# A change to a kernel

A Trainium2 kernel in Tile for eight cores. Each change is traced through the code before it is run; then its result is given, and at the end why.

## The inputs

From the reference program:

~~~python
kernel_name = 'mk_perceiver_d1_seqx_r2_32679e'
~~~

The reference program's inputs, by name, type and shape, before any split over the cores:

~~~text
x: bfloat16 [8, 128, 512]
ctx_1024: bfloat16 [8, 2048, 512]
L0_xattn_wq: bfloat16 [512, 512]
L0_xattn_bq: bfloat16 [512]
L0_xattn_wk: bfloat16 [512, 512]
L0_xattn_bk: bfloat16 [512]
L0_xattn_wv: bfloat16 [512, 512]
L0_xattn_bv: bfloat16 [512]
L0_xattn_wo: bfloat16 [512, 512]
L0_xattn_bo: bfloat16 [512]
L0_attn_Wq: bfloat16 [1024, 512]
L0_attn_Wk: bfloat16 [1024, 512]
L0_attn_Wv: bfloat16 [1024, 512]
L0_attn_Wo: bfloat16 [512, 1024]
L0_attn_lq1: bfloat16 [16, 32]
L0_attn_lk1: bfloat16 [16, 32]
L0_attn_lq2: bfloat16 [16, 32]
L0_attn_lk2: bfloat16 [16, 32]
L0_attn_rms_scale: bfloat16 [64]
L0_ffn_gate_w: bfloat16 [512, 8]
L0_ffn_gate_b: bfloat16 [8]
L0_ffn_expert_w: bfloat16 [8, 512, 512]
L0_ffn_expert_b: bfloat16 [8, 512]
~~~

## The kernel

This version passes the check below.

~~~python
from concourse import mybir
import concourse.bass as bass
from concourse.masks import make_identity
FP = mybir.dt.float32
BF = mybir.dt.bfloat16
AF = mybir.ActivationFunctionType
ALU = mybir.AluOpType
AX = mybir.AxisListType
ET = mybir.EngineType
CORES = ("core_a", "core_b", "hbm")
def input_shard_spec():
    return {"x": (CORES, None, None), "ctx_1024": (CORES, None, None)}
def kernel(tc, ins, outs):
    nc = tc.nc
    with tc.tile_pool(name="sb", bufs=1) as sb, tc.tile_pool(name="rot", bufs=2) as rot, \
            tc.tile_pool(name="ps", bufs=1, space=bass.MemoryType.PSUM) as ps:
        with tc.manual_schedule(engines={ET.PE, ET.DVE, ET.Activation, ET.Pool}):
            fin = compute(tc, nc, ins, sb, rot, ps)
        every = sb.tile([128, 2, 8, 256], BF, name="every", tag="PT2")
        with tc.collective(replica_groups=[list(range(8))], shared_outs=[every[:]], sems=2) as cc:
            for i in range(2):
                cc.remote_dma_broadcast_einops(every[:, i], fin[i][:], remote_sem=cc.sems[i], repeat="R p f -> S p R f")
            for i in range(2):
                cc.wait_inc(cc.sems[i], 16, acquire=[every[:, i]])
                nc.sync.dma_start(out=outs[0][:, :, i * 256:(i + 1) * 256].rearrange("r p f -> p r f"), in_=every[:, i])
def compute(tc, nc, ins, sb, rot, ps):
    x_d = ins["x"][0]
    ctx_d = ins["ctx_1024"][0]
    D, NCH = 512, 4
    SC = 32.0 ** -0.5
    V_, A_, G_, mm = nc.vector, nc.scalar, nc.gpsimd, nc.tensor.matmul
    def wtile(shape=(128, 512), dt=FP):
        return ps.tile(list(shape), dt, name="w", tag="w", bufs=2)
    def stile(shape=(128, 512), dt=FP):
        return ps.tile(list(shape), dt, name="s", tag="s", bufs=5)
    def otile(shape=(128, 512), dt=FP):
        return ps.tile(list(shape), dt, name="o", tag="o", bufs=1)
    def hslice(i):
        return slice(i * 256, (i + 1) * 256)
    def load_T(name, src, pieces=1):
        rows, cols = src.shape
        t = sb.tile([128, cols // 128, rows], BF, name=name, tag=name)
        r = rows // pieces
        for i in range(pieces):
            nc.sync.dma_start_transpose(out=t[:, :, i * r:(i + 1) * r], in_=src[i * r:(i + 1) * r, :])
        return t
    zz = sb.tile([128, 512], BF, name="zz")
    V_.memset(zz[:], 0.0)
    x_sb = sb.tile([128, D], BF, name="x_sb")
    A_.dma_start(out=x_sb[:], in_=x_d)
    A_.preload_act_table_set("natural_log_exp_and_others")
    bqk = sb.tile([128, 2, 4], BF, name="bqk")
    wk_d = ins["L0_xattn_wk"]
    wkT = sb.tile([128, 4, 512], BF, name="wkT")
    nc.sync.dma_start_transpose(out=wkT[:, :, 0:256], in_=wk_d[0:256, :])
    cT = [load_T("cT0", ctx_d[0:512, :])]
    with nc.allow_non_contiguous_dma(reason="small bias"):
        nc.sync.dma_start(out=bqk[:, 1], in_=ins["L0_xattn_bk"].rearrange("(m p) -> p m", p=128))
        nc.sync.dma_start_transpose(out=wkT[:, :, 256:512], in_=wk_d[256:512, :])
        wvT = load_T("wvT", ins["L0_xattn_wv"][:, :])
        wqT = load_T("wqT", ins["L0_xattn_wq"][:, :])
        nc.sync.dma_start(out=bqk[:, 0], in_=ins["L0_xattn_bq"].rearrange("(m p) -> p m", p=128))
    for c in range(1, NCH):
        cT.append(load_T(f"cT{c}", ctx_d[c * 512:(c + 1) * 512, :]))
    woT = load_T("woT", ins["L0_xattn_wo"][:, :])
    aqT = load_T("aqT", ins["L0_attn_Wq"][:, :])
    akT = load_T("akT", ins["L0_attn_Wk"][:, :])
    avT = load_T("avT", ins["L0_attn_Wv"][:, :])
    aoT = load_T("aoT", ins["L0_attn_Wo"][:, :])
    ident = sb.tile([128, 128], BF, name="ident")
    make_identity(nc, ident[:])
    V = [sb.tile([128, 16, 33], BF, name=f"V{i}") for i in range(16)]
    for i in range(16):
        G_.memset(V[i][:, :, 32:33], 1.0)
    maskn = sb.tile([128, 4, 128], BF, name="maskn")
    G_.memset(maskn[:], 0.0)
    G_.affine_select(out=maskn[:], in_=maskn[:], pattern=[[0, 4], [1, 128]], compare_op=ALU.is_ge,
                     fill=-30000.0, base=0, channel_multiplier=-1)
    maskf = maskn[:].rearrange("p a b -> p (a b)")
    bo_r = sb.tile([1, D], BF, name="bo_r")
    G_.dma_start(out=bo_r[:], in_=ins["L0_xattn_bo"].rearrange("(o d) -> o d", o=1))
    bv_bc = sb.tile([128, D], BF, name="bv_bc")
    G_.dma_start(out=bv_bc[:], in_=ins["L0_xattn_bv"].rearrange("(o d) -> o d", o=1).broadcast_to([128, D]))
    lq = []
    for n in ("lq1", "lk1", "lq2", "lk2"):
        t = sb.tile([1, 16, 32], BF, name=n)
        G_.dma_start(out=t[:], in_=ins["L0_attn_" + n].rearrange("(o h) d -> o h d", o=1))
        lq.append(t)
    identn = sb.tile([128, 128], BF, name="identn")
    G_.tensor_scalar(identn[:], ident[:], -1.0, None, op0=ALU.mult)
    gb_r = sb.tile([1, 8], BF, name="gb_r")
    G_.dma_start(out=gb_r[:], in_=ins["L0_ffn_gate_b"].rearrange("(o d) -> o d", o=1))
    gw = sb.tile([128, 4, 8], BF, name="gw")
    G_.dma_start(out=gw[:], in_=ins["L0_ffn_gate_w"].rearrange("(k p) e -> p k e", p=128))
    eb = sb.tile([8, D], BF, name="eb")
    G_.dma_start(out=eb[:], in_=ins["L0_ffn_expert_b"][:, :])
    rs = sb.tile([128, 1], BF, name="rs")
    for i in range(2):
        G_.dma_start(out=rs[i * 64:(i + 1) * 64], in_=ins["L0_attn_rms_scale"].rearrange("(p o) -> p o", o=1))
    pr = []
    for a, b in ((0, 1), (2, 3)):
        t = rot.tile([1, 16, 32], FP, name="pr", tag="t2")
        G_.tensor_tensor(out=t[:], in0=lq[a][:], in1=lq[b][:], op=ALU.mult)
        pr.append(t)
    eps = sb.tile([128, 1], FP, name="eps")
    V_.memset(eps[:], 1e-5)
    ones1 = sb.tile([1, 128], FP, name="ones1")
    V_.memset(ones1[:], 1.0)
    ones1b = sb.tile([1, 128], BF, name="ones1b")
    V_.memset(ones1b[:], 1.0)
    onec = sb.tile([128, 1], BF, name="onec")
    V_.memset(onec[:], 1.0)
    def warm(s, n):
        for _ in range(n):
            mm(s[:], lhsT=zz[:, 0:128], rhs=zz[:], start=True, stop=False, skip_group_check=True)
    def fill_mask(s):
        mm(s[:], lhsT=ident[:], rhs=maskf, start=True, stop=False, skip_group_check=True)
    def ln_stats(parts, name):
        st = sb.tile([128, len(parts), 6], FP, name=name + "st")
        mv = sb.tile([128, 2], FP, name=name + "mv")
        rstd = sb.tile([128, 1], FP, name=name + "rs")
        for i, p in enumerate(parts):
            V_.bn_stats(out=st[:, i], in_=p)
        V_.bn_aggr(out=mv[:], in_=st[:])
        A_.activation(rstd[:], mv[:, 1:2], AF.Ln, bias=eps[:], scale=1.0)
        A_.activation(rstd[:], rstd[:], AF.Exp, scale=-0.5)
        return mv, rstd
    def ln_apply_T(parts, mv, rstd, name):
        h = sb.tile([128, 512], BF, name=name + "h", tag="lnh")
        hT = sb.tile([128, 4, 128], BF, name=name + "hT", tag="lnhT")
        xc = sb.tile([128, 256], FP, name=name + "xc", tag="lnxc")
        nmr = sb.tile([128, 1], FP, name=name + "nmr")
        V_.tensor_scalar(xc[:], parts[0], mv[:, 0:1], None, op0=ALU.subtract)
        V_.scalar_tensor_tensor(out=nmr[:], in0=mv[:, 0:1], scalar=-1.0, in1=rstd[:], op0=ALU.mult, op1=ALU.mult)
        V_.tensor_scalar(h[:, hslice(0)], xc[:], rstd[:], None, op0=ALU.mult)
        A_.activation(h[:, hslice(1)], parts[1], AF.Identity, bias=nmr[:], scale=rstd[:])
        for i in range(2):
            p = (otile, stile)[i]((128, 2, 128), BF)
            for k in range(2):
                kk = i * 2 + k
                nc.tensor.transpose(p[:, k], h[:, kk * 128:(kk + 1) * 128], ident[:])
            V_.tensor_copy(hT[:, 2 * i:2 * i + 2], p[:])
        return hT
    warm(stile(), 9)
    qT = sb.tile([128, 4, 128], BF, name="qT")
    KT = [[sb.tile([128, 512], BF, name=f"KT{c}_{m}") for m in range(4)] for c in range(NCH)]
    PTc = [sb.tile([128, 16, 4, 128], BF, name=f"PT{c}", tag=f"PT{c}") for c in range(NCH)]
    bqkf = sb.tile([128, 2, 4], FP, name="bqkf")
    def K_mm(g):
        c, m = divmod(g, 4)
        kp = stile() if g < 2 else wtile()
        for k in range(4):
            mm(kp[:], lhsT=wkT[:, k, m * 128:(m + 1) * 128], rhs=cT[c][:, k], start=(k == 0), stop=(k == 3))
        return kp
    def K_unit(g, kp=None):
        c, m = divmod(g, 4)
        kp = kp or K_mm(g)
        if g < 4:
            A_.activation(KT[c][m][:], kp[:], AF.Identity, bias=bqkf[:, 1, m:m + 1])
        else:
            V_.tensor_scalar(KT[c][m][:], kp[:], bqkf[:, 1, m:m + 1], None, op0=ALU.add)
    def V_unit(kt):
        c, t = divmod(kt, 4)
        vp = wtile()
        for k in range(4):
            mm(vp[:], lhsT=cT[c][:, k, t * 128:(t + 1) * 128], rhs=wvT[:, k], start=(k == 0), stop=(k == 3))
        V_.tensor_tensor(out=V[kt][:, :, 0:32], in0=vp[:].rearrange("p (h d) -> p h d", d=32),
                         in1=bv_bc[:].rearrange("p (h d) -> p h d", d=32), op=ALU.add)
    def S_batch(g):
        c, m = divmod(g, 4)
        s = [stile() for _ in range(4)]
        for t in range(4):
            for j in range(4):
                r = slice(32 * j, 32 * j + 32)
                mm(s[j][:, t * 128:(t + 1) * 128], lhsT=KT[c][m][r, t * 128:(t + 1) * 128],
                   rhs=qT[r, m], start=True, stop=True)
        for j in range(4):
            A_.activation(PTc[c][:, m * 4 + j], s[j][:].rearrange("p (a b) -> p a b", b=128), AF.Exp, scale=SC)
    O = [None, None]
    okf = sb.tile([128, 64], BF, name="okf")
    okv = sb.tile([128, 64], FP, name="okv")
    okc = sb.tile([128, 64], FP, name="okc")
    rl = okv[:, 0:16].unsqueeze(2)
    def clamp(a, b):
        G_.tensor_scalar(okc[:, a:b], okv[:, a:b], 2.0 ** -60, 2.0 ** 60, op0=ALU.max, op1=ALU.min)
    def PV_unit(kt, g=0, heads=range(8)):
        c, t = divmod(kt, 4)
        if O[g] is None:
            O[g] = (otile, stile)[g]()
        for hh in heads:
            h = g * 8 + hh
            mm(O[g][:, hh * 33:(hh + 1) * 33], lhsT=PTc[c][:, h, t], rhs=V[kt][:, h],
               start=(kt == 0 and hh == 0), stop=(kt == 15), skip_group_check=True)
    mv, rstd = ln_stats([x_sb[:]], "ln1")
    kp01 = [K_mm(0), K_mm(1)]
    h1T = ln_apply_T([x_sb[:, hslice(0)], x_sb[:, hslice(1)]], mv, rstd, "ln1")
    V_.tensor_copy(bqkf[:, 1], bqk[:, 1])
    K_unit(0, kp01[0])
    K_unit(1, kp01[1])
    K_unit(2)
    K_unit(3)
    V_unit(0)
    V_.tensor_copy(bqkf[:, 0], bqk[:, 0])
    qp = stile((128, 4, 128))
    for m in range(4):
        for k in range(4):
            mm(qp[:, m], lhsT=wqT[:, k, m * 128:(m + 1) * 128], rhs=h1T[:, k], start=(k == 0), stop=(k == 3))
    V_.tensor_tensor(out=qT[:], in0=qp[:], in1=bqkf[:, 0].unsqueeze(2).broadcast_to([128, 4, 128]), op=ALU.add)
    V_unit(1)
    plan = ["V2 V3", "K4 V4", "K5 V5", "K6 V6", "K7 V7", "K8 V8", "K9 P0 P1 P2", "K10 V9", "K11 V10", "K12 V11",
            "K13 P3 P4 P5", "K14 V12", "K15 V13", "V14 P6 P7 P8", "V15 P9 P10 P11", ""]
    for g in range(16):
        S_batch(g)
        for u in plan[g].split():
            {"K": K_unit, "V": V_unit, "P": PV_unit}[u[0]](int(u[1:]))
        if g == 6:
            sm = [sb.tile([1, 16], FP, name=f"sm{i}") for i in range(2)]
            ex = [sb.tile([1, 16], FP, name=f"ex{i}") for i in range(2)]
            V_.reduce_sum(out=sm[0][:], in_=pr[0][:], axis=AX.X)
        if g == 7:
            V_.reduce_sum(out=sm[1][:], in_=pr[1][:], axis=AX.X)
        if g == 9:
            for i in range(2):
                A_.activation(ex[i][:], sm[i][:], AF.Exp)
        if g == 10:
            rsf = sb.tile([128, 1], FP, name="rsf")
            V_.tensor_scalar(rsf[:], rs[:], 1.0 - 0.8, None, op0=ALU.mult)
            lam1 = sb.tile([1, 2, 16], FP, name="lam1")
            V_.scalar_tensor_tensor(out=lam1[:, 0], in0=ex[0][:], scalar=0.8, in1=ex[1][:], op0=ALU.add, op1=ALU.subtract)
            V_.scalar_tensor_tensor(out=lam1[:, 1], in0=lam1[:, 0], scalar=-1.0, in1=lam1[:, 0], op0=ALU.mult, op1=ALU.max)
            V_.tensor_scalar(lam1[:, 1], lam1[:, 1], 1.0, None, op0=ALU.add)
            V_.reciprocal(lam1[:, 1], lam1[:, 1])
    ewt = [sb.tile([128, 4, 4, 512], BF, name=f"ew{i}", tag=f"PT{i}") for i in range(2)]
    ew = [ewt[e // 4][:, e % 4] for e in range(8)]
    for e in range(8):
        nc.sync.dma_start(out=ew[e], in_=ins["L0_ffn_expert_w"][e].rearrange("(k p) d -> p k d", p=128))
    co = sb.tile([128, 16, 32], BF, name="co")
    cof = co[:].rearrange("p h d -> p (h d)")
    coT = sb.tile([128, 4, 128], BF, name="coT")
    xw = [wtile((128, 256)) for _ in range(2)]
    def resid(i):
        mm(xw[i][:], lhsT=ident[:], rhs=x_sb[:, hslice(i)], start=True, stop=False, skip_group_check=True)
        mm(xw[i][:], lhsT=ones1b[:], rhs=bo_r[:, hslice(i)], start=False, stop=False, skip_group_check=True)
    def norm(g):
        og = O[g][:, 0:264].rearrange("p (h d) -> p h d", d=33)
        hs = slice(g * 8, g * 8 + 8)
        V_.reciprocal(rl[:, hs], og[:, :, 32:33])
        V_.tensor_tensor(out=co[:, hs], in0=og[:, :, 0:32], in1=rl[:, hs].broadcast_to([128, 8, 32]), op=ALU.mult)
    def tr(g):
        p = otile((128, 2, 128), BF)
        for k in range(2):
            kk = g * 2 + k
            nc.tensor.transpose(p[:, k], cof[:, kk * 128:(kk + 1) * 128], ident[:])
        V_.tensor_copy(coT[:, 2 * g:2 * g + 2], p[:])
    def wo(hg, i):
        mm(xw[i][:], lhsT=coT[:, hg], rhs=woT[:, hg, hslice(i)], start=False, stop=(hg == 3), skip_group_check=True)
    for kt in range(8):
        PV_unit(kt, 1)
    for kt in range(12, 16):
        PV_unit(kt, 0)
    norm(0)
    for kt in range(8, 12):
        PV_unit(kt, 1)
    for kt in range(12, 16):
        PV_unit(kt, 1, range(4))
    tr(0)
    for kt in range(12, 16):
        PV_unit(kt, 1, range(4, 8))
    norm(1)
    clamp(0, 16)
    resid(0)
    resid(1)
    lam2 = sb.tile([128, 2, 16], FP, name="lam2")
    lps = stile((128, 2, 16))
    mm(lps[:], lhsT=ones1[:], rhs=lam1[:], start=True, stop=True)
    A_.activation(lam2[:], lps[:], AF.Copy)
    lam, la = lam2[:, 0], lam2[:, 1]
    tr(1)
    S2 = [stile() for _ in range(4)]
    for i in range(2):
        wo(0, i)
        wo(1, i)
    for i in range(2):
        wo(2, i)
        wo(3, i)
    xwa = [p[:] for p in xw]
    mv, rstd = ln_stats(xwa, "ln2")
    for j in (0, 1, 2, 3, 0, 1, 2, 3):
        fill_mask(S2[j])
    h2T = ln_apply_T(xwa, mv, rstd, "ln2")
    x1h = sb.tile([128, D], BF, name="x1h")
    x1l = sb.tile([128, D], BF, name="x1l")
    for i in range(2):
        A_.activation(x1h[:, hslice(i)], xw[i][:], AF.Copy)
        V_.tensor_tensor(out=x1l[:, hslice(i)], in0=xw[i][:], in1=x1h[:, hslice(i)], op=ALU.subtract)
    aq = sb.tile([128, 8, 128], BF, name="aq")
    ak = sb.tile([128, 8, 128], BF, name="ak")
    V2 = sb.tile([128, 1024], BF, name="V2")
    P2 = sb.tile([128, 8, 4, 128], BF, name="P2", tag="PT3")
    def qk_unit(half, dst, w, pt, eng):
        p = pt((128, 4, 128))
        for kh in range(2):
            for mi in range(4):
                m = half * 4 + mi
                for k in range(2 * kh, 2 * kh + 2):
                    mm(p[:, mi], lhsT=w[:, k, m * 128:(m + 1) * 128], rhs=h2T[:, k],
                       start=(k == 0 and mi == 0), stop=(k == 3), skip_group_check=True)
        if eng is A_:
            A_.activation(dst[:, half * 4:half * 4 + 4], p[:], AF.Copy)
        else:
            V_.tensor_copy(dst[:, half * 4:half * 4 + 4], p[:])
    def v_unit(half, pt):
        p = pt()
        for k in range(4):
            mm(p[:], lhsT=h2T[:, k], rhs=avT[:, k, half * 512:(half + 1) * 512], start=(k == 0), stop=(k == 3))
        V_.tensor_tensor(out=V2[:, half * 512:(half + 1) * 512].rearrange("p (h d) -> p h d", d=64),
                         in0=p[:].rearrange("p (h d) -> p h d", d=64),
                         in1=la[:, half * 8:half * 8 + 8].unsqueeze(2).broadcast_to([128, 8, 64]), op=ALU.mult)
    def s2_unit(half, S):
        for mi in range(4):
            for j in range(4):
                r = slice(32 * j, 32 * j + 32)
                m = half * 4 + mi
                mm(S[j][:, mi * 128:(mi + 1) * 128], lhsT=ak[r, m], rhs=aq[r, m], start=False, stop=(mi == 3), skip_group_check=True)
        for j in (1, 3, 0, 2):
            A_.activation(P2[:, half * 4 + j], S[j][:].rearrange("p (a b) -> p a b", b=128), AF.Exp, scale=SC)
    oc = sb.tile([128, 16, 64], BF, name="oc")
    ocf = oc[:].rearrange("p h d -> p (h d)")
    ocT = sb.tile([128, 8, 128], BF, name="ocT")
    yw = None
    post = [None, None]
    def pv2(half):
        hs = slice(half * 8, half * 8 + 8)
        Lp = [wtile((128, 8)) for _ in range(2)]
        Oh = [(otile if half == 0 and i == 0 else stile)() for i in range(2)]
        r2 = sb.tile([128, 8], FP, name=f"r2{half}")
        l1s = sb.tile([128, 8], FP, name=f"l1s{half}")
        t2 = rot.tile([128, 512], BF, name="t2", tag="t2b")
        for comp in (1, 0):
            for j in (comp, comp + 2):
                for mi in range(4):
                    hl = 2 * mi + j // 2
                    mm(Lp[comp][:, hl:hl + 1], lhsT=P2[:, half * 4 + j, mi], rhs=onec[:],
                       start=(j < 2 and mi == 0), stop=True, skip_group_check=True)
            if comp == 1:
                ks = slice(16 + half * 16, 24 + half * 16)
                V_.reciprocal(okv[:, ks], Lp[1][:])
                V_.tensor_tensor(out=r2[:], in0=okv[:, ks], in1=lam[:, hs], op=ALU.mult)
            else:
                V_.tensor_tensor(out=r2[:], in0=r2[:], in1=Lp[0][:], op=ALU.mult)
                A_.activation(okv[:, half * 16 + 24:half * 16 + 32], Lp[0][:], AF.Copy)
                V_.tensor_tensor(out=l1s[:], in0=Lp[0][:], in1=la[:, hs], op=ALU.mult)
                G_.tensor_tensor(out=l1s[:], in0=l1s[:], in1=l1s[:], op=ALU.mult)
                clamp(16 + half * 16, 32 + half * 16)
            for j in (comp, comp + 2):
                for mi in range(4):
                    hl = 2 * mi + j // 2
                    h = half * 8 + hl
                    mm(Oh[comp][:, hl * 64:(hl + 1) * 64], lhsT=P2[:, half * 4 + j, mi], rhs=V2[:, h * 64:(h + 1) * 64],
                       start=(j < 2 and mi == 0), stop=(comp == 1), skip_group_check=True)
        V_.tensor_tensor(out=t2[:].rearrange("p (h d) -> p h d", d=64), in0=Oh[1][:].rearrange("p (h d) -> p h d", d=64),
                         in1=r2[:].unsqueeze(2).broadcast_to([128, 8, 64]), op=ALU.mult)
        sq = rot.tile([128, 8, 64], BF, name="sq", tag="sq")
        post[half] = (Oh[0], t2, sq, l1s)
    def sub2(half):
        o, t2, sq, l1s = post[half]
        mm(o[:], lhsT=identn[:], rhs=t2[:], start=False, stop=True, skip_group_check=True)
        A_.activation(sq[:], o[:].rearrange("p (h d) -> p h d", d=64), AF.Square)
    def rms2(half):
        o, t2, sq, l1s = post[half]
        ss = okv[:, 48 + half * 8:56 + half * 8]
        V_.reduce_sum(out=ss, in_=sq[:], axis=AX.X)
        V_.scalar_tensor_tensor(out=ss, in0=l1s[:], scalar=64e-5, in1=ss, op0=ALU.mult, op1=ALU.add)
        rr = sb.tile([128, 8], FP, name=f"rr{half}")
        A_.activation(rr[:], ss, AF.Ln, scale=1.0 / 64)
        A_.activation(rr[:], rr[:], AF.Exp, scale=-0.5)
        clamp(48 + half * 8, 56 + half * 8)
        return rr
    def oc2(half, rr):
        o = post[half][0]
        V_.tensor_tensor(out=oc[:, half * 8:half * 8 + 8], in0=o[:].rearrange("p (h d) -> p h d", d=64),
                         in1=rr[:].unsqueeze(2).broadcast_to([128, 8, 64]), op=ALU.mult)
    def tr2(half):
        p = stile((128, 4, 128), BF)
        for k in range(4):
            kk = half * 4 + k
            nc.tensor.transpose(p[:, k], ocf[:, kk * 128:(kk + 1) * 128], ident[:])
        A_.activation(ocT[:, half * 4:half * 4 + 2], p[:, 0:2], AF.Copy, scale=rsf[:])
        V_.tensor_scalar(ocT[:, half * 4 + 2:half * 4 + 4], p[:, 2:4], rsf[:], None, op0=ALU.mult)
    qk_unit(0, aq, aqT, otile, A_)
    qk_unit(0, ak, akT, stile, V_)
    qk_unit(1, aq, aqT, wtile, V_)
    s2_unit(0, S2)
    qk_unit(1, ak, akT, wtile, V_)
    v_unit(0, otile)
    S3 = [stile() for _ in range(4)]
    for j in (1, 3, 0, 2):
        fill_mask(S3[j])
    s2_unit(1, S3)
    pv2(0)
    v_unit(1, stile)
    pv2(1)
    x2w = [wtile((128, 256)) for _ in range(2)]
    yw = stile()
    sub2(0)
    for i in range(2):
        mm(x2w[i][:], lhsT=ident[:], rhs=x1h[:, hslice(i)], start=True, stop=False, skip_group_check=True)
        mm(x2w[i][:], lhsT=ident[:], rhs=x1l[:, hslice(i)], start=False, stop=False, skip_group_check=True)
    sub2(1)
    rr0 = rms2(0)
    rr1 = rms2(1)
    V_.tensor_tensor(out=okf[:], in0=okv[:], in1=okc[:], op=ALU.is_equal)
    flag = sb.tile([1, 1], mybir.dt.int32, name="flag")
    fp = otile((1, 64))
    mm(fp[:], lhsT=onec[:], rhs=okf[:], start=True, stop=True)
    oc2(0, rr0)
    oc2(1, rr1)
    fs = sb.tile([1, 64], FP, name="fs")
    fa = sb.tile([1, 1], FP, name="fa")
    A_.activation(fs[:], fp[:], AF.Copy, accum_out=fa[:])
    A_.activation(flag[:], fa[:], AF.Copy)
    warm(yw, 8)
    tr2(0)
    tr2(1)
    for i in range(2):
        for k in range(4):
            mm(x2w[i][:], lhsT=ocT[:, k], rhs=aoT[:, k, hslice(i)], start=False, stop=False, skip_group_check=True)
    for i in range(2):
        for k in range(4, 8):
            mm(x2w[i][:], lhsT=ocT[:, k], rhs=aoT[:, k, hslice(i)], start=False, stop=(k == 7), skip_group_check=True)
    rv = nc.values_load(flag[:], engines=[ET.PE, ET.DVE, ET.Activation], min_val=0, max_val=8192)
    with tc.If(rv < 8192):
        mm(x2w[0][:, 0:128], lhsT=ident[:], rhs=ident[:], start=True, stop=True, skip_group_check=True)
        A_.activation(oc[:, 0], x2w[0][:, 0:64], AF.Copy)
        V_.tensor_copy(h2T[:, 0], oc[:, 0:2])
    x2a = [p[:] for p in x2w]
    mv, rstd = ln_stats(x2a, "ln3")
    warm(yw, 6)
    h3T = ln_apply_T(x2a, mv, rstd, "ln3")
    gp = stile((128, 8))
    mm(gp[:], lhsT=ones1b[:], rhs=gb_r[:], start=True, stop=False, skip_group_check=True)
    for k in range(4):
        mm(gp[:], lhsT=h3T[:, k], rhs=gw[:, k], start=False, stop=(k == 3), skip_group_check=True)
    gm = sb.tile([128, 1], FP, name="gm")
    V_.reduce_max(out=gm[:], in_=gp[:], axis=AX.X, negate=True)
    ge = sb.tile([128, 8], FP, name="ge")
    gs = sb.tile([128, 1], FP, name="gs")
    A_.activation(ge[:], gp[:], AF.Exp, bias=gm[:], accum_out=gs[:])
    V_.tensor_scalar(gs[:], gs[:], 0.1, None, op0=ALU.mult)
    wsel = sb.tile([128, 8], FP, name="wsel")
    ws = sb.tile([128, 1], FP, name="ws")
    V_.scalar_tensor_tensor(out=wsel[:], in0=ge[:], scalar=gs[:], in1=ge[:], op0=ALU.is_ge, op1=ALU.mult, accum_out=ws[:])
    wz = sb.tile([128, 1], FP, name="wz")
    V_.scalar_tensor_tensor(out=wz[:], in0=ws[:], scalar=0.0, in1=ws[:], op0=ALU.is_equal, op1=ALU.add)
    V_.reciprocal(wz[:], wz[:])
    wb = sb.tile([128, 8], BF, name="wb")
    V_.tensor_scalar(wb[:], wsel[:], wz[:], None, op0=ALU.mult)
    V_.tensor_scalar(wsel[:], wsel[:], wz[:], None, op0=ALU.mult)
    wT = sb.tile([8, 128], BF, name="wT")
    fin = [sb.tile([128, 256], BF, name=f"fin{i}") for i in range(2)]
    ys = []
    def ffn_mm(n):
        i, e = divmod(n, 8)
        y = (otile if n in (7, 13) else stile)((128, 256))
        for k in range(4):
            mm(y[:], lhsT=h3T[:, k], rhs=ew[e][:, k, hslice(i)], start=(k == 0), stop=(k == 3))
        ys.append(y)
    for n in range(5):
        ffn_mm(n)
    wTp = otile((8, 128), BF)
    nc.tensor.transpose(wTp[:], wb[:], ident[:])
    base = sb.tile([128, 2, 256], FP, name="base", tag="cT1")
    ffn_mm(5)
    tmps = [sb.tile([128, 4, 256], FP, name=f"tmp{i}", tag=f"cT{2 + i}") for i in range(2)]
    used = {"z": 0, "pacc": 0, "accA": 0, "accB": 0}
    def ptile(tag):
        k = list(used).index(tag)
        used[tag] += 1
        return tmps[k // 2][:, k % 2 * 2 + used[tag] % 2]
    z0, z3 = ptile("z"), ptile("z")
    A_.activation(z0, ys[0][:], AF.Copy, scale=wsel[:, 0:1])
    A_.activation(wT[:], wTp[:], AF.Copy)
    A_.activation(z3, ys[3][:], AF.Copy, scale=wsel[:, 3:4])
    P0 = ptile("pacc")
    G_.tensor_tensor(out=P0, in0=z0, in1=z3, op=ALU.add)
    for i in range(2):
        mm(x2w[i][:], lhsT=wT[:], rhs=eb[:, hslice(i)], start=False, stop=True, skip_group_check=True)
        A_.activation(base[:, i], x2w[i][:], AF.Copy)
    P1 = ptile("pacc")
    G_.tensor_tensor(out=P1, in0=P0, in1=base[:, 0], op=ALU.add)
    for i in range(2):
        A = B = C = None
        P = base[:, 1] if i else P1
        for e in range(8):
            n = i * 8 + e
            w = wsel[:, e:e + 1]
            y = ys[n][:]
            if e in (0, 3):
                if i == 1:
                    z = ptile("z")
                    A_.activation(z, y, AF.Copy, scale=w)
                    p2 = ptile("pacc")
                    G_.tensor_tensor(out=p2, in0=z, in1=P, op=ALU.add)
                    P = p2
            elif e in (1, 2):
                t = ptile("acc" + "AB"[e - 1])
                V_.tensor_scalar(t, y, w, None, op0=ALU.mult)
                A, B = (t, B) if e == 1 else (A, t)
            elif e == 4:
                t = ptile("accB")
                V_.scalar_tensor_tensor(out=t, in0=y, scalar=w, in1=B, op0=ALU.mult, op1=ALU.add)
                B = t
            else:
                t = ptile("accA" if e != 6 else "accB")
                V_.scalar_tensor_tensor(out=t, in0=y, scalar=w, in1=A if e != 6 else B, op0=ALU.mult, op1=ALU.add)
                if e == 6:
                    B = t
                else:
                    A = t
                if e == (7, 5)[i]:
                    t = ptile("accB")
                    V_.tensor_tensor(out=t, in0=B, in1=P, op=ALU.add)
                    B = t
            if n + 6 < 16:
                ffn_mm(n + 6)
        V_.tensor_tensor(out=fin[i][:], in0=A, in1=B, op=ALU.add)
    return fin
~~~

## The check

Each version is built for the chip and then run in the instruction-level simulator with its race detector on. The run must end, and the outputs must be finite and agree with the reference within bounds. A version can fail by a data race, a semaphore race, a deadlock, NaN or inf, wrong values, a read of memory that it has not written, or a refusal by the build. The simulator fills memory that was never written with NaN and refuses most reads of bytes that still belong to an earlier tile. Tile gives a tile its slot at its first write; tiles of one tag take their slots in the order in which the code first writes them, while other ready work may be reordered; a deadlock over slots is found when the kernel is built.

## Change 1, to the kernel above

~~~diff
--- before.py
+++ after.py
@@ -75,7 +75,7 @@
     maskn = sb.tile([128, 4, 128], BF, name="maskn")
     G_.memset(maskn[:], 0.0)
     G_.affine_select(out=maskn[:], in_=maskn[:], pattern=[[0, 4], [1, 128]], compare_op=ALU.is_ge,
-                     fill=-30000.0, base=0, channel_multiplier=-1)
+                     fill=-1e30, base=0, channel_multiplier=-1)
     maskf = maskn[:].rearrange("p a b -> p (a b)")
     bo_r = sb.tile([1, D], BF, name="bo_r")
     G_.dma_start(out=bo_r[:], in_=ins["L0_xattn_bo"].rearrange("(o d) -> o d", o=1))
@@ -295,24 +295,24 @@
         V_.tensor_tensor(out=x1l[:, hslice(i)], in0=xw[i][:], in1=x1h[:, hslice(i)], op=ALU.subtract)
     aq = sb.tile([128, 8, 128], BF, name="aq")
     ak = sb.tile([128, 8, 128], BF, name="ak")
-    V2 = sb.tile([128, 1024], BF, name="V2")
+    V2 = sb.tile([128, 1024], BF, name="Vs")
     P2 = sb.tile([128, 8, 4, 128], BF, name="P2", tag="PT3")
-    def qk_unit(half, dst, w, pt, eng):
+    def qk_unit(half, dst, w, pt, eng, hT):
         p = pt((128, 4, 128))
         for kh in range(2):
             for mi in range(4):
                 m = half * 4 + mi
                 for k in range(2 * kh, 2 * kh + 2):
-                    mm(p[:, mi], lhsT=w[:, k, m * 128:(m + 1) * 128], rhs=h2T[:, k],
+                    mm(p[:, mi], lhsT=w[:, k, m * 128:(m + 1) * 128], rhs=hT[:, k],
                        start=(k == 0 and mi == 0), stop=(k == 3), skip_group_check=True)
         if eng is A_:
             A_.activation(dst[:, half * 4:half * 4 + 4], p[:], AF.Copy)
         else:
             V_.tensor_copy(dst[:, half * 4:half * 4 + 4], p[:])
-    def v_unit(half, pt):
+    def v_unit(half, pt, hT):
         p = pt()
         for k in range(4):
-            mm(p[:], lhsT=h2T[:, k], rhs=avT[:, k, half * 512:(half + 1) * 512], start=(k == 0), stop=(k == 3))
+            mm(p[:], lhsT=hT[:, k], rhs=avT[:, k, half * 512:(half + 1) * 512], start=(k == 0), stop=(k == 3))
         V_.tensor_tensor(out=V2[:, half * 512:(half + 1) * 512].rearrange("p (h d) -> p h d", d=64),
                          in0=p[:].rearrange("p (h d) -> p h d", d=64),
                          in1=la[:, half * 8:half * 8 + 8].unsqueeze(2).broadcast_to([128, 8, 64]), op=ALU.mult)
@@ -387,55 +387,134 @@
             nc.tensor.transpose(p[:, k], ocf[:, kk * 128:(kk + 1) * 128], ident[:])
         A_.activation(ocT[:, half * 4:half * 4 + 2], p[:, 0:2], AF.Copy, scale=rsf[:])
         V_.tensor_scalar(ocT[:, half * 4 + 2:half * 4 + 4], p[:, 2:4], rsf[:], None, op0=ALU.mult)
-    qk_unit(0, aq, aqT, otile, A_)
-    qk_unit(0, ak, akT, stile, V_)
-    qk_unit(1, aq, aqT, wtile, V_)
+    def softmax_rows(parts, Pm, l, name):
+        n = len(parts)
+        mx = rot.tile([128, 4], FP, name=name + "mx", tag="emx")
+        nb = rot.tile([128, 1], FP, name=name + "nb", tag="enb")
+        for c in range(n):
+            V_.reduce_max(out=mx[:, c:c + 1], in_=parts[c], axis=AX.X)
+        V_.reduce_max(out=nb[:], in_=mx[:, 0:n], axis=AX.X)
+        V_.tensor_scalar(nb[:], nb[:], -SC, None, op0=ALU.mult)
+        for c in range(n):
+            A_.activation(Pm[c], parts[c], AF.Exp, scale=SC, bias=nb[:], accum_out=l[:, c:c + 1])
+    def exact():
+        scr = sb.tile([128, 2, 16, 128], BF, name="scr", tag="PT3")
+        Pm, Pt = scr[:, 0], scr[:, 1]
+        lx = sb.tile([128, 4], FP, name="lx")
+        rx = sb.tile([128, 3], FP, name="rx")
+        for h in range(16):
+            m, j = divmod(h, 4)
+            r = slice(32 * j, 32 * j + 32)
+            s = [stile() for _ in range(4)]
+            for c in range(4):
+                mm(s[c][:], lhsT=qT[r, m], rhs=KT[c][m][r], start=True, stop=True)
+            softmax_rows([t[:] for t in s], [Pm[:, 4 * c:4 * c + 4].rearrange("p a b -> p (a b)") for c in range(4)], lx, f"ex{h}")
+            for c in range(4):
+                p = stile((128, 4, 128), BF)
+                for t in range(4):
+                    nc.tensor.transpose(p[:, t], Pm[:, 4 * c + t], ident[:])
+                V_.tensor_copy(Pt[:, 4 * c:4 * c + 4], p[:])
+            o = otile((128, 33))
+            for kt in range(16):
+                mm(o[:], lhsT=Pt[:, kt], rhs=V[kt][:, h], start=(kt == 0), stop=(kt == 15))
+            V_.reciprocal(rx[:, 0:1], o[:, 32:33])
+            V_.tensor_scalar(co[:, h], o[:, 0:32], rx[:, 0:1], None, op0=ALU.mult)
+        for g in range(2):
+            tr(g)
+        x1a = [p[:] for p in x2w]
+        for i in range(2):
+            mm(x1a[i], lhsT=ident[:], rhs=x_sb[:, hslice(i)], start=True, stop=False, skip_group_check=True)
+            mm(x1a[i], lhsT=ones1b[:], rhs=bo_r[:, hslice(i)], start=False, stop=False, skip_group_check=True)
+            for k in range(4):
+                mm(x1a[i], lhsT=coT[:, k], rhs=woT[:, k, hslice(i)], start=False, stop=(k == 3), skip_group_check=True)
+        mv, rstd = ln_stats(x1a, "ln2e")
+        hT = ln_apply_T(x1a, mv, rstd, "ln2e")
+        for i in range(2):
+            A_.activation(x1h[:, hslice(i)], x1a[i], AF.Copy)
+            V_.tensor_tensor(out=x1l[:, hslice(i)], in0=x1a[i], in1=x1h[:, hslice(i)], op=ALU.subtract)
+        for half in range(2):
+            qk_unit(half, aq, aqT, stile, V_, hT)
+            qk_unit(half, ak, akT, stile, V_, hT)
+            v_unit(half, stile, hT)
+        la2 = sb.tile([128, 16], FP, name="la2")
+        V_.scalar_tensor_tensor(out=la2[:], in0=la, scalar=64e-5, in1=la, op0=ALU.mult, op1=ALU.mult)
+        of = sb.tile([128, 2, 64], FP, name="of")
+        for h in range(16):
+            for comp in range(2):
+                m, j = divmod(2 * h + comp, 4)
+                r = slice(32 * j, 32 * j + 32)
+                s = stile((128, 128))
+                mm(s[:], lhsT=maskn[:, 0], rhs=ident[:], start=True, stop=False, skip_group_check=True)
+                mm(s[:], lhsT=aq[r, m], rhs=ak[r, m], start=False, stop=True, skip_group_check=True)
+                softmax_rows([s[:]], [Pm[:, comp]], lx, f"es{h}{comp}")
+                V_.reciprocal(rx[:, comp:comp + 1], lx[:, 0:1])
+                p = stile((128, 128), BF)
+                nc.tensor.transpose(p[:], Pm[:, comp], ident[:])
+                V_.tensor_copy(Pt[:, comp], p[:])
+                o = otile((128, 64))
+                mm(o[:], lhsT=Pt[:, comp], rhs=V2[:, h * 64:(h + 1) * 64], start=True, stop=True)
+                V_.tensor_scalar(of[:, comp], o[:], rx[:, comp:comp + 1], None, op0=ALU.mult)
+            V_.tensor_scalar(of[:, 1], of[:, 1], lam[:, h:h + 1], None, op0=ALU.mult)
+            V_.tensor_tensor(out=of[:, 0], in0=of[:, 0], in1=of[:, 1], op=ALU.subtract)
+            V_.tensor_tensor(out=of[:, 1], in0=of[:, 0], in1=of[:, 0], op=ALU.mult)
+            V_.reduce_sum(out=rx[:, 2:3], in_=of[:, 1], axis=AX.X)
+            V_.tensor_tensor(out=rx[:, 2:3], in0=rx[:, 2:3], in1=la2[:, h:h + 1], op=ALU.add)
+            A_.activation(rx[:, 2:3], rx[:, 2:3], AF.Ln, scale=1.0 / 64)
+            A_.activation(rx[:, 2:3], rx[:, 2:3], AF.Exp, scale=-0.5)
+            V_.tensor_scalar(oc[:, h], of[:, 0], rx[:, 2:3], None, op0=ALU.mult)
+        x1_to_x2()
+        for half in range(2):
+            tr2(half)
+        wo2()
+    def x1_to_x2():
+        for i in range(2):
+            mm(x2w[i][:], lhsT=ident[:], rhs=x1h[:, hslice(i)], start=True, stop=False, skip_group_check=True)
+            mm(x2w[i][:], lhsT=ident[:], rhs=x1l[:, hslice(i)], start=False, stop=False, skip_group_check=True)
+    def wo2():
+        for half in range(2):
+            for i in range(2):
+                for k in range(half * 4, half * 4 + 4):
+                    mm(x2w[i][:], lhsT=ocT[:, k], rhs=aoT[:, k, hslice(i)], start=False, stop=(k == 7), skip_group_check=True)
+    qk_unit(0, aq, aqT, otile, A_, h2T)
+    qk_unit(0, ak, akT, stile, V_, h2T)
+    qk_unit(1, aq, aqT, wtile, V_, h2T)
     s2_unit(0, S2)
-    qk_unit(1, ak, akT, wtile, V_)
-    v_unit(0, otile)
+    qk_unit(1, ak, akT, wtile, V_, h2T)
+    v_unit(0, otile, h2T)
     S3 = [stile() for _ in range(4)]
     for j in (1, 3, 0, 2):
         fill_mask(S3[j])
     s2_unit(1, S3)
     pv2(0)
-    v_unit(1, stile)
+    v_unit(1, stile, h2T)
     pv2(1)
     x2w = [wtile((128, 256)) for _ in range(2)]
     yw = stile()
     sub2(0)
-    for i in range(2):
-        mm(x2w[i][:], lhsT=ident[:], rhs=x1h[:, hslice(i)], start=True, stop=False, skip_group_check=True)
-        mm(x2w[i][:], lhsT=ident[:], rhs=x1l[:, hslice(i)], start=False, stop=False, skip_group_check=True)
+    x1_to_x2()
     sub2(1)
     rr0 = rms2(0)
     rr1 = rms2(1)
+    oc2(0, rr0)
+    oc2(1, rr1)
+    warm(yw, 8)
     V_.tensor_tensor(out=okf[:], in0=okv[:], in1=okc[:], op=ALU.is_equal)
+    tr2(0)
+    tr2(1)
     flag = sb.tile([1, 1], mybir.dt.int32, name="flag")
+    fs = sb.tile([1, 64], FP, name="fs")
+    fa = sb.tile([1, 1], FP, name="fa")
     fp = otile((1, 64))
     mm(fp[:], lhsT=onec[:], rhs=okf[:], start=True, stop=True)
-    oc2(0, rr0)
-    oc2(1, rr1)
-    fs = sb.tile([1, 64], FP, name="fs")
-    fa = sb.tile([1, 1], FP, name="fa")
     A_.activation(fs[:], fp[:], AF.Copy, accum_out=fa[:])
     A_.activation(flag[:], fa[:], AF.Copy)
-    warm(yw, 8)
-    tr2(0)
-    tr2(1)
-    for i in range(2):
-        for k in range(4):
-            mm(x2w[i][:], lhsT=ocT[:, k], rhs=aoT[:, k, hslice(i)], start=False, stop=False, skip_group_check=True)
-    for i in range(2):
-        for k in range(4, 8):
-            mm(x2w[i][:], lhsT=ocT[:, k], rhs=aoT[:, k, hslice(i)], start=False, stop=(k == 7), skip_group_check=True)
+    wo2()
     rv = nc.values_load(flag[:], engines=[ET.PE, ET.DVE, ET.Activation], min_val=0, max_val=8192)
-    with tc.If(rv < 8192):
-        mm(x2w[0][:, 0:128], lhsT=ident[:], rhs=ident[:], start=True, stop=True, skip_group_check=True)
-        A_.activation(oc[:, 0], x2w[0][:, 0:64], AF.Copy)
-        V_.tensor_copy(h2T[:, 0], oc[:, 0:2])
+    with tc.If(rv < 9000):
+        exact()
     x2a = [p[:] for p in x2w]
     mv, rstd = ln_stats(x2a, "ln3")
-    warm(yw, 6)
+    warm(stile(), 6)
     h3T = ln_apply_T(x2a, mv, rstd, "ln3")
     gp = stile((128, 8))
     mm(gp[:], lhsT=ones1b[:], rhs=gb_r[:], start=True, stop=False, skip_group_check=True)
~~~

### Trace

1. The hunks in order.
 - `maskn` fill goes from -30000.0 to -1e30.
 - `V2` gets the name "Vs", and so its own SBUF slot; `qk_unit` and `v_unit` take `hT` as an argument.
 - New functions: `softmax_rows` (rot tags emx, enb), `exact()` (scr on tag PT3, lx, rx, la2, of, PSUM tags s, o and `x2w`), `x1_to_x2`, `wo2`.
 - Main path: `oc2`, `warm(yw, 8)` and `tr2` now precede the `fp` matmul; the `okf` compare follows `oc2`.
 - The condition becomes `rv < 9000` with body `exact()`; the last warm uses `stile()` in place of `yw`.

2. Is the branch taken? `fp` sums 128 rows of 0/1 over 64 columns, so `fa` is at most 128*64 = 8192. `rv < 9000` always holds, and `exact()` always runs. The output therefore depends on `exact()` alone up to x2, and every line of it must be right.

3. Mask. `affine_select` keeps where b - p >= 0, so `maskn[k, q]` is 0 for k <= q. -1e30 is finite in bf16, and the identity product adds 0 * -1e30 = -0, no NaN. `AF.Exp` with `scale=SC` sees about -1.8e29 and gives 0, as it did at -5303. In `exact()`, `mm(s[:], lhsT=maskn[:, 0], rhs=ident[:])` yields out[q, k] = maskn[k, q], the right orientation for queries on partitions. Each row keeps its diagonal, so the maximum is finite.

4. Do the old values still exist when `exact()` reads them? It reads, among others, `qT`, `KT`, `V`, `x_sb`, `bo_r`, `woT`, `aqT`, `akT`, `avT`, `aoT`, `lam`, `la`, `rsf`. Tag reuse: ew uses PT0 and PT1; base and tmps use cT1..cT3. None of these is read in `exact()`. `V[2]` is named "V2", and the old `V2` tile carried that name, so it took over that slot. The rename to "Vs" is what gives the later tile a slot of its own beside `V[2]`, and no other tile is named "Vs". `scr` needs 2*16*128*2 = 8192 bytes in PT3's 16384, after P2's last read in `pv2(1)`.

5. Space, per partition. PT 65536; V 16*1056 = 16896; Vs 2048; KT 16384; cT 16384; wk/wv/wq/wo 16384; aq/ak/av/aoT 32768; rot 8192 (pr, t2b, sq); lq 4096; aq/ak 4096; oc/ocT 4096; x1h/x1l 2048; ln tiles 3072; thirteen 1 KiB tiles (zz, x_sb, maskn, bo_r, bv_bc, eb, qT, co, coT, fin as two halves, and the like) about 10 KiB; small ones about 4 KiB. The total is near 206500 bytes with the new 720. The limit is about 208 KiB. The growth is 1056 + 720 bytes plus padding, and about 6 KiB remains. It fits.

6. First loop, h = 0: m = 0, r = 0:32. `lhsT=qT[r, m]` is [32,128], `rhs=KT[c][m][r]` is [32,512], output [128,512] fills one bank. h = 6: m = 1, j = 2, r = 64:96. h = 15: m = 3, r = 96:128. This matches `PTc[c][:, m * 4 + j]`. `mx` columns 0..3 are all written before `mx[:, 0:n]` is read. `nb` becomes -SC*max, the right bias for `scale=SC`. Then `Pt[:, 4c+t]` is [keys, q], paired with `V[kt][:, h]` where kt = 4c+t. Column 32 of V is 1.0, so `o[:, 32:33]` is the row sum.

7. Do PSUM slots cycle? Tag s has 5 banks: four scores and one `p`. Before the If, `yw` ends at `warm(yw, 8)`, `post[1]`'s bank at `oc2(1)`, and the `tr2` tiles at their copies. The former `warm(yw, 6)` would have held a bank across the branch; it is now `warm(stile(), 6)`. Inside, p for c = 0 takes the fifth bank, and p for c = 1 takes the s[0] bank once its Exp is done. That Exp waits only on earlier PE and DVE work. `otile` has one bank: the next head's `o` waits for the `co[:, h]` write, which precedes it on DVE. `fp` now follows `oc2(0)`, which releases the otile of `post[0]`. No cycle forms.

8. Row tiles in one bank: `maskn` against ident uses all 128 rows, then `lhsT=aq[r, m]` uses 32 rows in the same bank. The Trainium skill's PSUM page names collisions between different row tiles of one tiling mode. Here the first matmul occupies the second's rows too, so the two are not disjoint row tiles. They start and complete in program order by the TensorE page. Score tiles of different heads share a bank only after an ACT read. This closes.

9. x1 recomputation. `x1a` is `x2w`; the first matmul has `start=True`, clearing each bank, and the values of `wo2` there are discarded unread. Then bo and `coT` by `woT` are added. `ln_apply_T(x1a, ..., "ln2e")` takes the lnhT slot; `h2T`'s last reader is `v_unit(1, stile, h2T)`, before the branch, since the old write to `h2T` in the If is gone. `x1h` and `x1l` are written from `x1a` before `x1_to_x2()` restarts the banks with `start=True`.

10. Second loop, h = 0, comp = 1: divmod(1, 4) gives m = 0, j = 1. h = 7, comp = 0: m = 3, j = 2. h = 15, comp = 1: m = 7, j = 3. `pv2` uses h = half*8 + 2*mi + j//2 with comp = j%2, the same mapping. `lx[:, 0:1]` is written by `accum_out` before its reciprocal. `of[:, 0] - lam*of[:, 1]` matches the main path's `identn` subtraction. V2 carries `la`, so the epsilon is 64e-5*la*la inside `Ln(scale=1/64)`; this agrees with `l1s` divided by the squared sum.

11. Tail. `x1_to_x2`, `tr2`, `wo2` rebuild x2 once; `wo2` has the old order (half, i, k) and stop at k = 7. The later `wT` matmul adds with `start=False`, bits still set. `x1_to_x2` and `wo2` are defined after `exact` but before its call, and `x2w` is assigned before it too.

12. Engines in the branch: `values_load` covers PE, DVE and Activation. `softmax_rows`, `tr`, `ln_stats`, `ln_apply_T`, `qk_unit(..., V_, hT)`, `v_unit` and `tr2` use those three only; no `G_` and no DMA. PSUM is read only by ACT and DVE, and each DVE instruction has at most one PSUM tensor. Functions are Exp, Ln, Copy, Identity, inside the preloaded set or fillers. How the builder treats a condition above the declared `max_val=8192` is not shown by the printed lines.

13. Weighing. Liveness, indices, mask orientation, slots and engines all close. The riskiest new access is the read of `V[2]` in `rhs=V[kt][:, h]` for kt = 2, closed by `name="Vs"`. What remains is the size of the always-taken branch and its handling by the builder. The forecast is a pass.

Verdict before the run: it passes the check (chance of passing: 82 in 100).

### Result

The version passed the check.

## Why change 1 passed

A near version deadlocked:

~~~text
concourse.bass_interp.DeadlockException: Deadlock detected!
Tile V2_1229 (needed by I-1330, InstTensorTensor from kernel.py::316) is waiting for a slot of tag 'V2' (without tag= or offset=, a tile's tag is its name) of pool 'sb' (bufs=1); all of that tag's slots are held by V2_145.
If the tiles on a line above must be live at the same time, raise bufs= for their tag or give some of them another tag.
Core 0, ins I-1374, InstReciprocal from kernel.py::347 deadlocked waiting for instruction I-1330, InstTensorTensor from kernel.py::316 to start in instruction I-1374
[cut]
~~~

From that version to this one:

~~~diff
--- before.py
+++ after.py
@@ -296,5 +296,5 @@
     aq = sb.tile([128, 8, 128], BF, name="aq")
     ak = sb.tile([128, 8, 128], BF, name="ak")
-    V2 = sb.tile([128, 1024], BF, name="V2")
+    V2 = sb.tile([128, 1024], BF, name="Vs")
     P2 = sb.tile([128, 8, 4, 128], BF, name="P2", tag="PT3")
     def qk_unit(half, dst, w, pt, eng, hT):
@@ -515,5 +515,5 @@
     x2a = [p[:] for p in x2w]
     mv, rstd = ln_stats(x2a, "ln3")
-    warm(yw, 6)
+    warm(stile(), 6)
     h3T = ln_apply_T(x2a, mv, rstd, "ln3")
     gp = stile((128, 8))
~~~

In the code, `exact()` reads every value tile again in `rhs=V[kt][:, h]`, after the main path has filled `V2`. The tiles of that list are named `f"V{i}"`, so `V[2]` has the name "V2". The deciding rule is in the message: without `tag=` a tile's tag is its name, and `sb` has `bufs=1`.

In the starting kernel the shared tag did no harm, because the last reads of `V[2]`, in `PV_unit`, come before `v_unit` first writes `V2`. Once `exact()` reads `V[2]` again, its slot stays held past that write. The change gives the later tile `name="Vs"`, so both live at once.

The near version lacks that name. Its message says V2_1229, needed by the `V_.tensor_tensor` of `v_unit` (I-1330), waits for a slot held by V2_145. I-1374, a reciprocal (likely the one in `pv2`), then waits behind it.

The other differing line, `warm(stile(), 6)`, ends the life of `yw` before the branch. The printed part of the message names no tile of tag "s", and a version with only that line reverted is not run. With `yw` held, four banks of "s" would be left. The four scores fit, and the first `p` could take the s[0] bank once its Exp is done, so whether that line is needed too stays open.

The trace in hindsight. Step 4 decided it: it found that `V[2]` is named "V2" and that the rename gives the later tile a slot of its own; the near run confirms this. Step 5 is false in "thirteen 1 KiB tiles": the list names nine such tiles plus two 512-byte `fin` halves, 10 KiB in all, which is the figure its total uses. Its "new 720" is 708 by the tile shapes, before padding. The total near 206500 bytes stands.

The result settles that the kernel fits, that the slots cycle, and that a condition above `max_val=8192` builds. Step 12 left that last point open. Step 8 infers that a 128-row matmul followed by a 32-row one in one bank is safe; the skill page speaks of row tiles of one tiling mode, so the chip side stays open.

To carry over. When new code reads an old tile again after later tiles have been written, compare the tags and default names, f-string names included, in a `bufs=1` pool: a shared name that was safe when the lives were disjoint becomes a slot deadlock where the new read cannot be reordered ahead of the later tile's first write.
